# Background projection and close tasks split into single-matmul steps scheduled between the main products, with layer 1 PSUM evacuation deferred by one chunk

A Trainium2 kernel in raw Bass, reviewed for correctness before it was run.

## The reference

~~~python
import numpy as np
import jax
import jax.numpy as jnp
def _softmax(x, axis=-1):
    return jax.nn.softmax(x, axis=axis)
def _gelu(x):
    return jax.nn.gelu(x, approximate=True)
def _silu(x):
    return jax.nn.silu(x)
def _sigmoid(x):
    return jax.nn.sigmoid(x)
def _layernorm(x, axis=-1, eps=1e-05):
    m = jnp.mean(x, axis=axis, keepdims=True)
    v = jnp.var(x, axis=axis, keepdims=True)
    return (x - m) / jnp.sqrt(v + eps)
def _scatter_add(tgt, idx, src, axis=0):
    return tgt.at[idx].add(src)
def _segment_sum(src, seg, n):
    return jax.ops.segment_sum(src, seg, n)
kernel_name = 'mk_xattn_seq_d2_seqx_r4_21ef65'
def setup_inputs(seed: int=0):
    np.random.seed(seed)
    _w = jnp.asarray
    def _rec_inputs():
        import jax
        import jax.numpy as jnp
        _rk = jax.random.key(seed)
        x = -0.000719 + 1.001 * jax.random.normal(jax.random.fold_in(_rk, 1), (4, 512, 320), jnp.float32)
        _lenS = 512 - jax.random.randint(jax.random.fold_in(_rk, 7), (4,), 0, max(1, 512 // 4) + 1, jnp.int32)
        _lenS2 = 1024 - jax.random.randint(jax.random.fold_in(_rk, 8), (4,), 0, max(1, 1024 // 4) + 1, jnp.int32)
        _ctx_2048P = jax.random.normal(jax.random.fold_in(_rk, 11), (4, 16, 512), jnp.float32)
        _ctx_2048c = jax.random.dirichlet(jax.random.fold_in(_rk, 511), 0.3 * jnp.ones((16,), jnp.float32), (4, 1024))
        _ctx_2048t = jnp.einsum('bsk,bkd->bsd', _ctx_2048c, _ctx_2048P)
        _ctx_2048t = _ctx_2048t * jax.lax.rsqrt(jnp.mean(jnp.square(_ctx_2048t)) + 1e-12) * 0.953939
        ctx_2048 = 0.00257118 + 0.99863 * (_ctx_2048t + 0.3 * jax.random.normal(jax.random.fold_in(_rk, 611), (4, 1024, 512), jnp.float32))
        fside_S_0 = jax.random.uniform(jax.random.fold_in(_rk, 12), (512,), jnp.float32, 0.0, 0.999706)
        return (x, ctx_2048, fside_S_0)
    x, ctx_2048, fside_S_0 = _rec_inputs()
    def _L0_xattn_setup():
        import jax, jax.numpy as jnp
        import numpy as np
        HEADS = 20
        NUM_TOKENS = 4
        IP_SCALE = 1.0
        SEM_SCALE = 0.5
        RESCALE = 1.0
        EPS = 1e-12
        def _l2norm(x, axis=-1):
            n = jnp.sqrt(jnp.sum(x * x, axis=axis, keepdims=True))
            return x / jnp.maximum(n, EPS)
        key = jax.random.key(seed)
        ks = jax.random.split(key, 10)
        B, S, C = (2, 256, 320)
        T, E = (81, 512)
        inp = {'hidden_states': jax.random.normal(ks[0], (B, S, C), jnp.float32), 'encoder_hidden_states': jax.random.normal(ks[1], (B, T, E), jnp.float32), 'spatial_mask': jax.random.uniform(ks[2], (S,), jnp.float32), 'W_q': jax.random.normal(ks[3], (C, C), jnp.float32) * C ** (-0.5), 'W_k': jax.random.normal(ks[4], (E, C), jnp.float32) * E ** (-0.5), 'W_v': jax.random.normal(ks[5], (E, C), jnp.float32) * E ** (-0.5), 'W_k_ip': jax.random.normal(ks[6], (E, C), jnp.float32) * E ** (-0.5), 'W_v_ip': jax.random.normal(ks[7], (E, C), jnp.float32) * E ** (-0.5), 'W_out': jax.random.normal(ks[8], (C, C), jnp.float32) * C ** (-0.5), 'b_out': jnp.zeros((C,), jnp.float32)}
        return inp
    _L0_xattn_all = _L0_xattn_setup()
    _L0_xattn_in = {k: v for k, v in _L0_xattn_all.items() if k in ('W_q', 'W_k', 'W_v', 'W_k_ip', 'W_v_ip', 'W_out', 'b_out')}
    del _L0_xattn_all
    def _L1_xattn_setup():
        import jax, jax.numpy as jnp
        import numpy as np
        NUM_HEADS = 20
        TEXT_LEN = 77
        IP_SCALE = 1.0
        def _attend(q, k, v, sm_scale):
            scores = jnp.einsum('bhsd,bhld->bhsl', q, k) * sm_scale
            probs = jax.nn.softmax(scores, axis=-1)
            return jnp.einsum('bhsl,bhld->bhsd', probs, v)
        def _split_heads(x, h):
            b, s, c = x.shape
            return x.reshape(b, s, h, c // h).transpose(0, 2, 1, 3)
        def _merge_heads(x):
            b, h, s, d = x.shape
            return x.transpose(0, 2, 1, 3).reshape(b, s, h * d)
        key = jax.random.key(seed)
        ks = jax.random.split(key, 8)
        B, S, C, CC, L = (8, 1024, 320, 512, TEXT_LEN + 4)
        sd_q = 1.0 / np.sqrt(C)
        sd_kv = 1.0 / np.sqrt(CC)
        return {'hidden_states': jax.random.normal(ks[0], (B, S, C), jnp.float32), 'encoder_hidden_states': jax.random.normal(ks[1], (B, L, CC), jnp.float32), 'Wq': jax.random.normal(ks[2], (C, C), jnp.float32) * sd_q, 'Wk': jax.random.normal(ks[3], (C, CC), jnp.float32) * sd_kv, 'Wv': jax.random.normal(ks[4], (C, CC), jnp.float32) * sd_kv, 'Wk_ip': jax.random.normal(ks[5], (C, CC), jnp.float32) * sd_kv, 'Wv_ip': jax.random.normal(ks[6], (C, CC), jnp.float32) * sd_kv, 'Wo': jax.random.normal(ks[7], (C, C), jnp.float32) * sd_q, 'bo': jnp.zeros((C,), jnp.float32)}
    _L1_xattn_all = _L1_xattn_setup()
    _L1_xattn_in = {k: v for k, v in _L1_xattn_all.items() if k in ('Wq', 'Wk', 'Wv', 'Wk_ip', 'Wv_ip', 'Wo', 'bo')}
    del _L1_xattn_all
    return {'x': x, 'ctx_2048': ctx_2048, 'fside_S_0': fside_S_0, 'L0_xattn_W_q': _L0_xattn_in['W_q'], 'L0_xattn_W_k': _L0_xattn_in['W_k'], 'L0_xattn_W_v': _L0_xattn_in['W_v'], 'L0_xattn_W_k_ip': _L0_xattn_in['W_k_ip'], 'L0_xattn_W_v_ip': _L0_xattn_in['W_v_ip'], 'L0_xattn_W_out': _L0_xattn_in['W_out'], 'L0_xattn_b_out': _L0_xattn_in['b_out'], 'L1_xattn_Wq': _L1_xattn_in['Wq'], 'L1_xattn_Wk': _L1_xattn_in['Wk'], 'L1_xattn_Wv': _L1_xattn_in['Wv'], 'L1_xattn_Wk_ip': _L1_xattn_in['Wk_ip'], 'L1_xattn_Wv_ip': _L1_xattn_in['Wv_ip'], 'L1_xattn_Wo': _L1_xattn_in['Wo'], 'L1_xattn_bo': _L1_xattn_in['bo']}
def reference(x, ctx_2048, fside_S_0, L0_xattn_W_q, L0_xattn_W_k, L0_xattn_W_v, L0_xattn_W_k_ip, L0_xattn_W_v_ip, L0_xattn_W_out, L0_xattn_b_out, L1_xattn_Wq, L1_xattn_Wk, L1_xattn_Wv, L1_xattn_Wk_ip, L1_xattn_Wv_ip, L1_xattn_Wo, L1_xattn_bo):
    import jax
    import jax.numpy as jnp
    def _L0_xattn_ref(hidden_states, encoder_hidden_states, spatial_mask, W_q, W_k, W_v, W_k_ip, W_v_ip, W_out, b_out):
        import jax, jax.numpy as jnp
        import numpy as np
        HEADS = 20
        NUM_TOKENS = 4
        IP_SCALE = 1.0
        SEM_SCALE = 0.5
        RESCALE = 1.0
        EPS = 1e-12
        def _l2norm(x, axis=-1):
            n = jnp.sqrt(jnp.sum(x * x, axis=axis, keepdims=True))
            return x / jnp.maximum(n, EPS)
        B, S, C = hidden_states.shape
        H = HEADS
        Dh = C // H
        attn_scale = Dh ** (-0.5)
        residual = hidden_states
        text_ehs = encoder_hidden_states[:, :-NUM_TOKENS]
        ip_ehs = encoder_hidden_states[:, -NUM_TOKENS:]
        def heads(x):
            return x.reshape(B, -1, H, Dh).transpose(0, 2, 1, 3)
        q = heads(hidden_states @ W_q)
        k_t = heads(text_ehs @ W_k)
        v_t = heads(text_ehs @ W_v)
        scores_t = jnp.einsum('bhsd,bhtd->bhst', q, k_t) * attn_scale
        probs_t = jax.nn.softmax(scores_t, axis=-1)
        text_out = jnp.einsum('bhst,bhtd->bhsd', probs_t, v_t)
        text_out = text_out.transpose(0, 2, 1, 3).reshape(B, S, C)
        k_ip = heads(ip_ehs @ W_k_ip)
        v_ip = heads(ip_ehs @ W_v_ip)
        attn_scores = jnp.einsum('bhsd,bhnd->bhsn', q, k_ip) * attn_scale
        qsem = jnp.einsum('bhst,bte->bhse', probs_t, text_ehs)
        qsem = _l2norm(qsem)
        ip_n = _l2norm(ip_ehs)
        sem = jnp.einsum('bhse,bne->bhsn', qsem, ip_n)
        sem = jax.lax.stop_gradient(sem)
        fused = attn_scores + SEM_SCALE * sem
        probs_ip = jax.nn.softmax(fused, axis=-1)
        probs_ip = probs_ip * spatial_mask[None, None, :, None]
        ip_out = jnp.einsum('bhsn,bhnd->bhsd', probs_ip, v_ip)
        ip_out = ip_out.transpose(0, 2, 1, 3).reshape(B, S, C)
        out = text_out + IP_SCALE * ip_out
        out = out @ W_out + b_out
        out = out + residual
        return out / RESCALE
    def _L1_xattn_ref(hidden_states, encoder_hidden_states, Wq, Wk, Wv, Wk_ip, Wv_ip, Wo, bo):
        import jax, jax.numpy as jnp
        import numpy as np
        NUM_HEADS = 20
        TEXT_LEN = 77
        IP_SCALE = 1.0
        def _attend(q, k, v, sm_scale):
            scores = jnp.einsum('bhsd,bhld->bhsl', q, k) * sm_scale
            probs = jax.nn.softmax(scores, axis=-1)
            return jnp.einsum('bhsl,bhld->bhsd', probs, v)
        def _split_heads(x, h):
            b, s, c = x.shape
            return x.reshape(b, s, h, c // h).transpose(0, 2, 1, 3)
        def _merge_heads(x):
            b, h, s, d = x.shape
            return x.transpose(0, 2, 1, 3).reshape(b, s, h * d)
        residual = hidden_states
        B, S, C = hidden_states.shape
        H = NUM_HEADS
        D = C // H
        sm_scale = 1.0 / jnp.sqrt(jnp.asarray(D, hidden_states.dtype))
        text = encoder_hidden_states[:, :TEXT_LEN, :]
        ip = encoder_hidden_states[:, TEXT_LEN:, :]
        q = _split_heads(hidden_states @ Wq.T, H)
        k = _split_heads(text @ Wk.T, H)
        v = _split_heads(text @ Wv.T, H)
        out_text = _merge_heads(_attend(q, k, v, sm_scale))
        k_ip = _split_heads(ip @ Wk_ip.T, H)
        v_ip = _split_heads(ip @ Wv_ip.T, H)
        out_ip = _merge_heads(_attend(q, k_ip, v_ip, sm_scale))
        out = out_text + IP_SCALE * out_ip
        out = out @ Wo.T + bo
        return out + residual
    x = _L0_xattn_ref(x, ctx_2048, fside_S_0, L0_xattn_W_q, L0_xattn_W_k, L0_xattn_W_v, L0_xattn_W_k_ip, L0_xattn_W_v_ip, L0_xattn_W_out, L0_xattn_b_out)
    x = _L1_xattn_ref(x, ctx_2048, L1_xattn_Wq, L1_xattn_Wk, L1_xattn_Wv, L1_xattn_Wk_ip, L1_xattn_Wv_ip, L1_xattn_Wo, L1_xattn_bo)
    return x
_drawn_inputs = setup_inputs
def setup_inputs(seed=0):
    import zlib
    import numpy as np
    out = dict(_drawn_inputs(seed))
    spreads = {'L0_xattn_b_out': (0.0, 0.1), 'L1_xattn_bo': (0.0, 0.1)}
    factors = {}
    for name, (base, spread) in spreads.items():
        noise = np.random.default_rng([zlib.crc32(name.encode()), seed]).standard_normal(out[name].shape)
        drawn = base * np.exp(spread * noise) if base else spread * noise
        out[name] = jnp.asarray(drawn.astype(out[name].dtype))
    for name, factor in factors.items():
        out[name] = (out[name] * factor).astype(out[name].dtype)
    return out
~~~

## The kernel before

This version passed the check below.

Parts that the change does not touch are left out, as marked.

~~~python
from collections import deque
from contextlib import ExitStack
from functools import partial
import concourse.bass as bass
from concourse import mybir
ALU = mybir.AluOpType
ACT = mybir.ActivationFunctionType
F32 = mybir.dt.float32
F32R = mybir.dt.float32r
BF16 = mybir.dt.bfloat16
AX_X = mybir.AxisListType.X
P = 128
HEADS = 20
GROUP = 2
RING = 4
LOOK_MAX = 2
LOOK_LOAD = 3
IP = 4
TEXT1 = 77
EPS = 1e-12
SEM_SCALE = 0.5
ORDER = [(0, 0), (0, 1), (1, 0), (0, 2), (1, 1), (0, 3), (1, 2), (1, 3)]
Q_PARTS = (0, 0, 0, 1, 1, 2)
K_PARTS = (0, 1, 2, 0, 1, 0)
VCOLS = 41
CTX_COL = 16
SUM_COL = 32
AHEAD = 3
P_SLOTS = AHEAD + 1
LOW_LAG = 1
E_SLOTS = 3
# ... lines 32 to 37 left out
class Bank:
    def __init__(self, tensor):
        self.tensor, self.free = tensor, []
    def __getitem__(self, key):
        return self.tensor[key]
class Queues:
    def __init__(self):
        self.q = {name: [] for name in ("pe", "act", "dve", "pool", "sp")}
        self.seen = {name: {} for name in self.q}
    def put(self, engine, fn, waits=(), sig=None, by=1):
        seen = self.seen[engine]
        need = {}
        for w in waits:
            if w is not None and seen.get(w[0], 0) < w[1]:
                need[w[0]] = max(need.get(w[0], 0), w[1])
# ... lines 53 to 63 left out
def cross_attention_pair(nc, a, out):
    D = a["xT"].shape[1]
    B, SQ = a["xT"].shape[0], a["xT"].shape[2]
    E, T = a["ctxT"].shape[1], a["ctxT"].shape[2]
    DH = D // HEADS
    SCALE = float(DH) ** -0.5
    NM = -(-D // P)
    NE = E // P
    NT = T // P
    ST = SQ // P
    HS = HEADS * ST
    TEXT0 = T - IP
    NG = HEADS // GROUP
# ... lines 77 to 79 left out
    with ctx:
        def sb(name, shape, dt=F32):
            return ctx.enter_context(nc.sbuf_tensor(name, shape, dt))
        def bank(name):
            return Bank(ctx.enter_context(nc.psum_tensor(name, [P, 512], F32)))
        def sem(name):
            return Sem(ctx.enter_context(nc.semaphore(name)))
        def scratch(name, shape, dt):
            return nc.dram_tensor(name, shape, dt, kind="Internal").ap()
# ... lines 89 to 118 left out
        MR = GROUP * ST
# ... lines 120 to 154 left out
        spare = bank("spare")
        s_const = sem("s_const")
        s_mem = sem("s_mem")
        s_x = sem("s_x")
        s_ctx = sem("s_ctx")
        s_wq = sem("s_wq")
        s_w = sem("s_w")
        s_tok = [sem(f"s_tok{i}") for i in range(2)]
        s_ring = [sem(f"s_ring{i}") for i in range(RING)]
        s_ring_v = [sem(f"s_ring_v{i}") for i in range(RING)]
        s_rows = [sem(f"s_rows{i}") for i in range(RING)]
        s_scr = [sem(f"s_scr{i}") for i in range(2)]
        s_part = [sem(f"s_part{i}") for i in range(2)]
        s_vout = [sem(f"s_vout{i}") for i in range(2)]
        s_res = [sem(f"s_res{i}") for i in range(1)]
        s_xout = [sem(f"s_xout{i}") for i in range(1)]
        s_score = sem("s_score")
        s_exp = sem("s_exp")
        s_lo = sem("s_lo")
        s_lo_pool = sem("s_lo_pool")
        s_main = sem("s_main")
        s_acc = sem("s_acc")
        s_text = sem("s_text")
        s_sq = sem("s_sq")
        s_av = sem("s_av")
        s_bg = sem("s_bg")
        s_dve = sem("s_dve")
        s_pool = sem("s_pool")
        s_act = sem("s_act")
        qs = Queues()
        put = qs.put
        def dve(fn, *waits):
            return put("dve", fn, waits, s_dve)
        def pool(fn, *waits):
            return put("pool", fn, waits, s_pool)
        def act(fn, *waits):
            return put("act", fn, waits, s_act)
        def dma(dst, src, s, *waits):
            return put("sp", partial(nc.sync.dma_start, dst, src), waits, s, 16)
        bg_banks = deque([spare, av0, *acc])
        def take():
            bg_banks.rotate(-1)
            return bg_banks[0]
        def bg_mm(bg, fns, *waits):
            for fn in fns[:-1]:
                put("pe", fn, (*waits, *bg.free))
            return put("pe", fns[-1], (*waits, *bg.free), s_bg)
        def bg_read(bg, fn, *waits):
            t = dve(fn, *waits)
            bg.free = [t]
            return t
        state = {"ring_used": [None] * RING, "x1": [None] * B, "x_in": None, "ctx_t": None,
                 "w_q": None, "w": None, "part": 0, "vst": 0,
                 "part_out": [None, None], "v_out": [None, None],
                 "scr_read": [(), ()], "qk_done": [(), ()], "v_done": [(), ()], "v_block": [None, None]}
        later = deque()
        now = [0]
        def settle():
            while later:
                later.popleft()[1]()
        def project(u):
            layer, b = ORDER[u]
            par = u % 2
            tasks = []
            box = {}
            def loads():
                src = a["xT"][b] if layer == 0 else x1_scr[b]
                for m in range(NM):
                    box["x"] = dma(x_in[0:mw[m], m, :], src[P * m:P * m + mw[m], :], s_x,
                                   state["x_in"], *( [state["x1"][b]] if layer else []))
                    box["wq"] = dma(w_q[0:mw[m], m, :], a[f"wq{layer}"][P * m:P * m + mw[m], :], s_wq,
                                    state["w_q"])
                box["ctx"] = dma(ctx_t[:], a["ctxT"][b].rearrange("(c p) t -> p c t", p=P), s_ctx,
                                 state["ctx_t"])
                dma(w_text[:, :, 0:D], a[f"wk{layer}"].rearrange("(c p) n -> p c n", p=P), s_w, state["w"])
                box["wk"] = dma(w_ip[:], a[f"wkip{layer}"].rearrange("(c p) n -> p c n", p=P), s_w, state["w"])
            tasks.append(loads)
            def split3(bg, w, n, dst):
                while len(later) > 1:
                    later.popleft()[1]()
                i = state["part"] % 2
                state["part"] += 1
                f, r, h = part_f[0:w, i, 0:n], part_r[0:w, i, 0:n], part_bf[0:w, i, :, 0:n]
                t = bg_read(bg, partial(nc.vector.tensor_copy, f, bg[0:w, 0:n]), (s_bg, s_bg.value), state["part_out"][i])
                t = dve(partial(nc.vector.tensor_copy, h[:, 0, :], f), t)
                t = pool(partial(nc.gpsimd.tensor_tensor, r, f, h[:, 0, :], ALU.subtract), t)
                def lower():
                    t1 = dve(partial(nc.vector.tensor_copy, h[:, 1, :], r), t)
                    t1 = pool(partial(nc.gpsimd.tensor_tensor, h[:, 2, :], r, h[:, 1, :], ALU.subtract), t1)
                    state["part_out"][i] = put("sp", partial(nc.sync.dma_start, dst, h),
                                               (t1, *state["scr_read"][par]), s_part[i], 16)
                    state["qk_done"][par] = tuple(x for x in state["part_out"] if x)
                later.append((now[0] + 2, lower))
            def q_task(m):
                def go():
                    w, bg = mw[m], take()
                    bg_mm(bg, [partial(nc.tensor.matmul, bg[0:w, 0:SQ], w_q[0:mw[k], k, P * m:P * m + w],
                                                   x_in[0:mw[k], k, :], start=(k == 0), stop=(k == NM - 1))
                           for k in range(NM)], box["x"], box["wq"])
                    state["x_in"] = state["w_q"] = (s_bg, s_bg.value)
                    split3(bg, w, SQ, q_scr[par, :, P * m:P * m + w, :].rearrange("j p t -> p j t"))
                return go
            tasks += [q_task(m) for m in range(NM)]
            def k_task(m, half):
                def go():
                    w, bg = mw[m], take()
                    t0 = half * 512
                    edge = (TEXT0 if layer == 0 else TEXT1) - t0
                    edge = max(0, min(512, edge))
                    fns = []
                    for wt, lo, hi in ((w_text, 0, edge), (w_ip, edge, 512)):
                        if layer == 1 or True:
                            for k in range(NE):
                                if hi > lo:
                                    fns.append(partial(nc.tensor.matmul, bg[0:w, lo:hi], wt[:, k, P * m:P * m + w], ctx_t[:, k, t0 + lo:t0 + hi],
                                        start=(k == 0), stop=(k == NE - 1)))
                    bg_mm(bg, fns, box["ctx"], box["wk"])
                    state["w"] = state["ctx_t"] = (s_bg, s_bg.value)
                    split3(bg, w, 512, k_scr[par, :, P * m:P * m + w, t0:t0 + 512].rearrange("j p t -> p j t"))
                return go
            tasks += [k_task(m, half) for m in range(NM) for half in range(T // 512)]
            def v_loads():
                dma(w_text[:, :, 0:D], a[f"wv{layer}"].rearrange("(c p) n -> p c n", p=P), s_w, state["w"])
                box["wv"] = dma(w_ip[:], a[f"wvip{layer}"].rearrange("(c p) n -> p c n", p=P), s_w, state["w"])
            tasks.append(v_loads)
            ip_cols = ctx_t[:, :, T - IP:T]
            def ip_norm():
                t = dve(partial(nc.vector.tensor_tensor, ip_sq[:], ip_cols, ip_cols, ALU.mult), box["ctx"])
                bg = take()
                bg_mm(bg, [partial(nc.tensor.matmul, bg[:, 0:IP], ones[:], ip_sq[:, k, :],
                                               start=(k == 0), stop=(k == NE - 1)) for k in range(NE)], t, t_mem)
                t = bg_read(bg, partial(nc.vector.tensor_copy, ip_n[:, 0, :], bg[:, 0:IP]), (s_bg, s_bg.value))
                box["root"] = act(partial(nc.scalar.activation, ip_n[:, 1, :], ip_n[:, 0, :], ACT.Sqrt), t)
            def ip_scale():
                t = dve(partial(nc.vector.tensor_scalar, ip_n[:, 0, :], ip_n[:, 1, :], EPS, None, ALU.max), box["root"])
                t = dve(partial(nc.vector.reciprocal, ip_n[:, 1, :], ip_n[:, 0, :]), t)
                box["ipn"] = dve(partial(nc.vector.tensor_tensor, w_text[:, :, D:D + IP], ip_cols, ip_n[:, 1:2, :].broadcast_to([P, NE, IP]), ALU.mult),
                    t, state["w"])
            def ip_values():
                t = dve(partial(nc.vector.tensor_copy, ip_rep[:], ip_cols.rearrange("p c (o n) -> p c o n", o=1).broadcast_to([P, NE, HEADS, IP])),
                    box["ctx"])
                bg = take()
                bg_mm(bg, [partial(nc.tensor.matmul, bg[0:HEADS * IP, 0:D],
                                               ip_rep[:, k, :, :].rearrange("p h n -> p (h n)"), w_ip[:, k, :],
                                               start=(k == 0), stop=(k == NE - 1)) for k in range(NE)],
                      t, box["wv"])
                state["v_block"][par] = bg_read(bg, partial(nc.vector.tensor_tensor, v_block[:, par, :], bg[0:HEADS * IP, 0:D], head_block[:], ALU.mult),
                    (s_bg, s_bg.value), t_const)
                state["w"] = state["ctx_t"] = (s_bg, s_bg.value)
            if layer == 0:
                tasks += [ip_norm, ip_values, ip_scale]
            def v_task(blk):
                def go():
                    text = layer == 0 or blk == NT
                    c = 0 if blk == NT else blk
                    w = TEXT1 if blk == NT else P
                    n = D + IP if layer == 0 else D
                    bg = take()
                    wt = w_text if text else w_ip
                    bg_mm(bg, [partial(nc.tensor.matmul, bg[0:w, 0:n], ctx_t[:, k, c * P:c * P + w], wt[:, k, 0:n],
                                                   start=(k == 0), stop=(k == NE - 1)) for k in range(NE)],
                          box["ctx"], box["wv"], box.get("ipn"))
                    state["w"] = state["ctx_t"] = (s_bg, s_bg.value)
                    i = state["vst"] % 2
                    state["vst"] += 1
                    f, st = v_f[0:w, i, :], v_stage[0:w, i, :, :]
                    vf = f[:, 0:D].rearrange("p (h d) -> p h d", d=DH)
                    stf = v_stage.bitcast(F32)[0:w, i, :, :]
                    free = state["v_out"][i]
                    one = ip_rows if layer == 1 and blk == 0 else ones_col
                    t = bg_read(bg, partial(nc.vector.tensor_scalar, f[:, 0:n], bg[0:w, 0:n], one[0:w, 0:1], None, ALU.mult),
                                (s_bg, s_bg.value), free, t_const, t_mem)
                    t1 = dve(partial(nc.vector.tensor_copy, st[:, :, 0:DH], vf), t)
                    t2 = dve(partial(nc.vector.tensor_copy, st[:, :, 2 * DH:2 * DH + 1], one[0:w, 0:1].rearrange("p (a b) -> p a b", a=1).broadcast_to([w, HEADS, 1])), free)
                    t3 = pool(partial(nc.gpsimd.tensor_tensor, st[:, :, DH:2 * DH], vf, stf[:, :, 0:DH], ALU.subtract), t1)
                    cols = 2 * DH + 1
                    if layer == 0:
                        ctx_ip = f[:, D:D + IP].rearrange("p (a n) -> p a n", a=1).broadcast_to([w, HEADS, IP])
                        t2 = dve(partial(nc.vector.tensor_copy, st[:, :, cols:cols + IP], ctx_ip), t)
                        t2 = dve(partial(nc.vector.tensor_tensor, st[:, :, cols + IP:cols + 2 * IP], ctx_ip,
                                                           stf[:, :, cols:cols + IP], ALU.subtract), t2)
                        cols += 2 * IP
                    state["v_out"][i] = put("sp", partial(nc.sync.dma_start, v_scr[par, blk, 0:w, :].rearrange("p (h v) -> p h v", v=VCOLS)[:, :, 0:cols], stf[:, :, 0:cols]),
                        (t2, t3, *state["scr_read"][par]), s_vout[i], 16)
                    state["v_done"][par] = tuple(x for x in state["v_out"] if x)
                return go
            tasks += [v_task(blk) for blk in range(NT if layer == 0 else NT + 1)]
            return tasks
        def load_qk(g):
            u, gi = divmod(g, NG)
            layer, par, slot = ORDER[u][0], u % 2, g % RING
            h0 = gi * GROUP
            w = (state["ring_used"][slot], *state["qk_done"][par])
            for j in range(GROUP):
                dma(k_ring[96:102, slot, j, :], row_const[:, layer, :], s_ring[slot], t_row_const, *w)
            for i in range(6):
                rows = slice(DH * i, DH * i + DH)
                dma(k_ring[rows, slot, :, :],
                    k_scr[par, K_PARTS[i], h0 * DH:(h0 + GROUP) * DH, :].rearrange("(h d) t -> d h t", d=DH),
                    s_ring[slot], *w)
                t = dma(q_ring[rows, slot, :, :],
                        q_scr[par, Q_PARTS[i], h0 * DH:(h0 + GROUP) * DH, :].rearrange("(h d) t -> d h t", d=DH),
                        s_ring[slot], *w)
            ring_ready[g] = t
            state["scr_read"][par] = (*state["scr_read"][par][-2 * RING:], t)
        def load_v(g):
            u, gi = divmod(g, NG)
            layer, par, slot = ORDER[u][0], u % 2, g % RING
            h0 = gi * GROUP
            w = (state["ring_used"][slot], *state["v_done"][par])
            cols = slice(h0 * VCOLS, (h0 + GROUP) * VCOLS)
            if layer == 0:
# ... lines 367 to 380 left out
        def maxima(g):
# ... lines 382 to 384 left out
            last = {}
            def half_task(j, st, half):
                def go():
                    bg = take()
# ... lines 389 to 392 left out
                    mp = max_parts[:, gp, j, st, :]
                    def top(i, lo, hi):
                        return bg_read(bg, partial(nc.vector.tensor_reduce, mp[:, i:i + 1], bg[:, lo:hi], AX_X, ALU.max), ready)
                    if layer == 0:
# ... lines 397 to 452 left out
        def close(u):
# ... lines 454 to 497 left out
            def fuse_probs():
# ... lines 499 to 502 left out
                n2s = n2.rearrange("p (s h) -> p s h", h=HEADS)
                t = dve(partial(nc.vector.tensor_tensor, n2s, n2s, mask_s[:].rearrange("p (s o) -> p s o", o=1).broadcast_to([P, ST, HEADS]), ALU.mult),
                    t, t_const)
                box["probs"] = dve(partial(nc.vector.tensor_tensor, fu, fu, bc(n2, IP), ALU.mult), t)
            def probs_rows():
                bg = take()
                bg_mm(bg, [partial(nc.tensor.transpose, bg[0:HEADS * IP, st * P:(st + 1) * P],
                                                    fused[:, st * HEADS * IP:(st + 1) * HEADS * IP], ident[:])
                       for st in range(ST)], box["probs"], t_const)
                box["pt"] = bg_read(bg, partial(nc.vector.tensor_copy, probs_t, bg[0:HEADS * IP, :]), (s_bg, s_bg.value))
            if layer == 0:
                tasks += [fuse, fuse_exp, fuse_probs, probs_rows]
            def turn(m):
                def go():
                    w, bg = mw[m], take()
                    fl = [attn[:, st, :, :].rearrange("p h d -> p (h d)")[:, P * m:P * m + w] for st in range(ST)]
                    if layer == 0:
                        fns = [partial(nc.tensor.matmul, bg[0:w, :], v_block[:, par, P * m:P * m + w], probs_t,
                                                  start=True, stop=True)]
                        fns += [partial(nc.tensor.matmul, bg[0:w, st * P:(st + 1) * P], fl[st], ident[:],
                                                          start=False, stop=True, skip_group_check=True)
                                for st in range(ST)]
                        bg_mm(bg, fns, box["attn"], box["pt"], state["v_block"][par], t_const)
                    else:
                        bg_mm(bg, [partial(nc.tensor.transpose, bg[0:w, st * P:(st + 1) * P], fl[st], ident[:])
                               for st in range(ST)], box["attn"], t_const)
                    box["o"] = bg_read(bg, partial(nc.vector.tensor_copy, o_t[0:w, m, :], bg[0:w, :]), (s_bg, s_bg.value))
                return go
            tasks += [turn(m) for m in range(NM)]
            def finish(m):
                def go():
                    w, i, bg = mw[m], 0, take()
                    src = a["xT"][b] if layer == 0 else x1_scr[b]
                    r = put("sp", partial(nc.sync.dma_start, x_res[0:w, i, :], src[P * m:P * m + w, :]),
                            (fin_free[i], state["x1"][b] if layer else None), s_res[i], 16)
                    bg_mm(bg, [partial(nc.tensor.matmul, bg[0:w, :], w_o[layer][0:mw[k], k, P * m:P * m + w],
                                                   o_t[0:mw[k], k, :], start=(k == 0), stop=(k == NM - 1))
                           for k in range(NM)], box["o"], t_const)
                    state["ctx_t"] = (s_bg, s_bg.value)
                    t = bg_read(bg, partial(nc.vector.scalar_tensor_tensor, x_out[0:w, i, :], bg[0:w, :], bias[0:w, layer, m:m + 1], x_res[0:w, i, :],
                        ALU.add, ALU.add), (s_bg, s_bg.value), r, xout_free[i])
                    fin_free[i] = t
                    dst = (x1_scr if layer == 0 else out)[b, P * m:P * m + w, :]
                    xout_free[i] = put("sp", partial(nc.sync.dma_start, dst, x_out[0:w, i, :]), (t,), s_xout[i], 16)
                    if layer == 0:
                        state["x1"][b] = xout_free[i]
                        x1_stores.setdefault(b, {})[i] = xout_free[i]
                return go
            tasks += [finish(m) for m in range(NM)]
            return tasks
        fin_free, xout_free, x1_stores = [None], [None], {}
        chunks = [(u, h, c) for u in range(units) for h in range(HEADS) for c in range(NT)]
        exp_done = {}
        lo_done = {}
        main_done = {}
        rows_free = [None, None]
        def rows_of(u, c):
            return P - IP if ORDER[u][0] == 0 and c == NT - 1 else P
        def scores(n):
            u, h, c = chunks[n]
            layer = ORDER[u][0]
            g, j = u * NG + h // GROUP, h % GROUP
            slot, kk = g % RING, rows_of(u, c)
            depth = 96 + 3 * (layer + 1)
            bank_s, ps, es = score[n % 2], n % P_SLOTS, n % E_SLOTS
            t = put("pe", partial(nc.tensor.matmul, bank_s[0:kk, :], k_ring[0:depth, slot, j, c * P:c * P + kk],
                                             q_ring[0:depth, slot, j, :], start=True, stop=True),
                    (ring_ready[g], rows_ready[g], exp_done.get(n - 2)), s_score)
            put("act", partial(nc.scalar.activation, prob[0:kk, es, :], bank_s[0:kk, :], ACT.Exp, scale=SCALE),
                (t, lo_done.get(n - E_SLOTS)))
            exp_done[n] = put("act", partial(nc.scalar.activation, prob_hi[0:kk, ps, :], bank_s[0:kk, :], ACT.Exp,
                                                            scale=SCALE),
                              (t, main_done.get(n - P_SLOTS)), s_exp)
        def low_part(n):
            u, h, c = chunks[n]
# ... lines 578 to 583 left out
        def products0(n, slot_hook):
# ... lines 585 to 589 left out
            for st in range(ST):
                cols = slice(st * P, (st + 1) * P)
                w = [exp_done[n], tok_ready[(b, c)]] + (acc[st].free if first else [])
                put("pe", partial(nc.tensor.matmul, acc[st][:, :], prob_hi[0:kk, ps, cols], tok_hi[0:kk, c, :],
                                             start=first, stop=False), w)
                put("pe", partial(nc.tensor.matmul, acc[st][:, :], prob_hi[0:kk, ps, cols], tok_lo[0:kk, c, :],
                                             start=False, stop=False))
                t = put("pe", partial(nc.tensor.matmul, acc[st][:, :], prob_lo[0:kk, ps, cols], tok_hi[0:kk, c, :],
                                                 start=False, stop=last), (lo_done[n],),
                        s_acc if last else None)
                if last:
                    ts = put("act", partial(nc.scalar.activation, squares[:, st % 2, :], acc[st][:, :], ACT.Square,
                        accum_out=sum_sq[:, u % 2, st, h:h + 1]), (t, (s_sq, s_sq.value - 1)), s_sq)
                    acc[st].free = [ts]
                slot_hook()
            for i, pr in enumerate((prob_hi, prob_lo)):
                t = put("pe", partial(nc.tensor.matmul, av0[0:VCOLS, :], v_ring[0:kk, slot, c, j * VCOLS:(j + 1) * VCOLS], pr[0:kk, ps, :],
                    start=(first and i == 0), stop=(last and i == 1)), (*av0.free, v_ready[g]),
                    s_main if i else None)
            main_done[n] = t
            tok_free[c] = t
            if last:
                t = put("act", partial(nc.scalar.activation, out_rows[0:VCOLS, h % 2, :], av0[0:VCOLS, :], ACT.Copy),
                        (t, rows_free[h % 2], t_mem), s_av)
                av0.free = [t]
                urgent.append((n + 1, lambda: turn_head(u, h, t)))
        def products1(n):
            u, h, c = chunks[n]
            g, j = u * NG + h // GROUP, h % GROUP
            slot, ps = g % RING, n % P_SLOTS
            first, last = c == 0, c == NT - 1
            image, text = acc[2 * (h % 2)], acc[1]
            M = 2 * DH + 1
            vc = slice(j * VCOLS, j * VCOLS + M)
            for i, pr in enumerate((prob_hi, prob_lo)):
                w = [v_ready[g], exp_done[n] if i == 0 else lo_done[n]]
                if first:
                    w += [*image.free, *text.free]
                    tt = put("pe", partial(nc.tensor.matmul, text[0:M, :], v_ring[0:TEXT1, slot, NT, vc],
                                           pr[0:TEXT1, ps, :], start=(i == 0), stop=(i == 1)), w, s_text)
                t = put("pe", partial(nc.tensor.matmul, image[0:M, :], v_ring[:, slot, c, vc], pr[:, ps, :],
                                      start=(first and i == 0), stop=(last and i == 1)), w, s_main if i else None)
            main_done[n] = t
            if first:
                text.free = [put("act", partial(nc.scalar.activation, out_rows[0:M, h % 2, :], text[0:M, :], ACT.Copy),
                                 (tt, rows_free[h % 2], t_mem), s_av)]
            if last:
                tb = put("act", partial(nc.scalar.activation, out_rows[64:64 + M, h % 2, :], image[0:M, :], ACT.Copy),
                         (t, rows_free[h % 2]), s_av)
                image.free = [tb]
                urgent.append((n + 3, lambda: turn_head(u, h, tb)))
        def turn_head(u, h, t):
            layer = ORDER[u][0]
            w = VCOLS if layer == 0 else 64 + 2 * DH + 1
            bg = take()
            bg_mm(bg, [partial(nc.tensor.transpose, bg[:, st * P:st * P + w], out_rows[0:w, h % 2, st * P:(st + 1) * P],
                                                ident[0:w, 0:w]) for st in range(ST)], t, t_const)
            rows_free[h % 2] = (s_bg, s_bg.value)
            src = bg[:, :].rearrange("p (s v) -> p s v", v=P)
            ready = (s_bg, s_bg.value)
            def add_parts(dst, lo, n):
                bg_read(bg, partial(nc.vector.tensor_reduce, heads_out[:, :, h, dst:dst + n],
                                    src[:, :, lo:lo + 2 * n].rearrange("p s (k d) -> p s d k", k=2),
                                    AX_X, ALU.add), ready, heads_read[0])
            add_parts(0, 0, DH)
            if layer == 0:
                add_parts(CTX_COL, 2 * DH + 1, IP)
                bg_read(bg, partial(nc.vector.tensor_copy, heads_out[:, :, h, SUM_COL:SUM_COL + 1],
                                    src[:, :, 2 * DH:2 * DH + 1]), ready, heads_read[0])
            else:
                add_parts(DH, 64, DH)
                bg_read(bg, partial(nc.vector.tensor_copy, heads_out[:, :, h, SUM_COL:SUM_COL + 2],
                                    src[:, :, 2 * DH:2 * DH + 65:64]), ready, heads_read[0])
        urgent = deque()
        c1 = [dma(ident[:], a["ident"], s_const), dma(head_block[:], a["head_block"], s_const),
              dma(row_const_f, a["row_const"], s_const), dma(ip_rows[:], a["ip_rows"], s_const),
              dma(mask_s[:], a["mask"], s_const)]
        for layer in range(2):
            for m in range(NM):
                c1.append(dma(w_o[layer][0:mw[m], m, :], a[f"wo{layer}"][P * m:P * m + mw[m], :], s_const))
                c1.append(dma(bias[0:mw[m], layer, m:m + 1], a[f"b{layer}"][P * m:P * m + mw[m], :], s_const))
        t_const = c1[-1]
        t_row_const = dve(partial(nc.vector.tensor_copy, row_const[:], row_const_f), t_const)
        put("dve", partial(nc.vector.memset, ones[:], 1.0), (), s_mem)
        put("dve", partial(nc.vector.memset, ones_col[:], 1.0), (), s_mem)
        t_mem = put("dve", partial(nc.vector.memset, out_rows[:], 0.0), (), s_mem)
        first_unit = project(0)
        for t in first_unit[:1 + NM + NM * (T // 512)]:
            t()
        settle()
        for g in range(LOOK_LOAD):
            load_qk(g)
        for c in range(2):
            load_tokens(ORDER[0][1], c)
        rest, top = first_unit[1 + NM + NM * (T // 512):], maxima(0)
        while rest or top:
            for queue in (rest[:1], top[:2]):
                for t in queue:
                    t()
            rest, top = rest[1:], top[2:]
        for c in range(2, NT):
            load_tokens(ORDER[0][1], c)
        for g in range(LOOK_LOAD):
            load_v(g)
        groups = units * NG
        per_group = GROUP * NT
        for n in range(AHEAD):
            scores(n)
            if n >= LOW_LAG:
                low_part(n - LOW_LAG)
        l0_units = [u for u in range(units) if ORDER[u][0] == 0]
        bgq, unit_q = deque(), deque()
        for g in range(groups):
            u, gi = divmod(g, NG)
            layer = ORDER[u][0]
            if gi == 0:
                bg_banks.clear()
                bg_banks.extend([spare] if layer == 0 else [spare, av0, acc[3]])
            if g + LOOK_LOAD < groups:
                settle()
                load_qk(g + LOOK_LOAD)
                load_v(g + LOOK_LOAD)
            if gi == 0:
                unit_q.clear()
                if u >= 1:
                    combine, *rest = close(u - 1)
                    urgent.append((now[0] + 3, combine))
                    unit_q.extend(rest)
                if u + 1 < units:
                    unit_q.extend(project(u + 1))
                per = -(-len(unit_q) // (NG - LOOK_LOAD))
            work = maxima(1) if g == 0 else []
            work += maxima(g + LOOK_MAX) if g + LOOK_MAX < groups else []
            mine = [unit_q.popleft() for _ in range(min(per, len(unit_q)))]
            for i in range(max(len(work), 1)):
                bgq.extend(work[i:i + 1])
                n = max(len(work), 1)
                bgq.extend(mine[len(mine) * i // n:len(mine) * (i + 1) // n])
            slots = per_group * (ST if layer == 0 else 1)
            total, done = len(bgq), [0, 0]
            def hook():
                done[0] += 1
                while later and later[0][0] <= now[0]:
                    later.popleft()[1]()
                if urgent and urgent[0][0] <= now[0]:
                    urgent.popleft()[1]()
                    if layer == 0:
                        return
                while bgq and done[1] < -(-total * done[0] // slots):
                    done[1] += 1
                    bgq.popleft()()
            for n in range(g * per_group, (g + 1) * per_group):
                now[0] = n
                if n + AHEAD < len(chunks):
                    scores(n + AHEAD)
                if layer == 1:
                    hook()
                if n + AHEAD - LOW_LAG < len(chunks):
                    low_part(n + AHEAD - LOW_LAG)
                if layer == 0:
                    products0(n, hook)
                else:
                    products1(n)
                _, h, c = chunks[n]
                if layer == 0 and h == HEADS - 1 and u != l0_units[-1]:
                    load_tokens(ORDER[l0_units[l0_units.index(u) + 1]][1], c)
            while bgq:
                bgq.popleft()()
            state["ring_used"][g % RING] = main_done[(g + 1) * per_group - 1]
        while urgent:
            urgent.popleft()[1]()
        for t in close(units - 1):
            t()
        qs.q["sp"].append(([x for x in xout_free], None, None, 0))
        block = ctx.enter_context(nc.Block())
        @block.tensor
        def _(e):
            qs.play("pe", e)
        @block.scalar
        def _(e):
            qs.play("act", e)
        @block.vector
# ... lines 772 to 784 left out
def kernel(**inputs):
# ... lines 786 to 790 left out
    B, S, D = x.shape
    T = c.shape[1]
# ... lines 793 to 813 left out
    aps = {k: nc.dram_tensor(f"in_{k}", v.shape, F32, kind="ExternalInput").ap() for k, v in arrays.items()}
    out = nc.dram_tensor("out_T", (B, D, S), F32, kind="ExternalOutput").ap()
# ... lines 816 to 819 left out
~~~

## The change

The background work (Q, K and V projections, layer 0 output turns and finishes) becomes generators that place one matmul per scheduling step, so that the tensor queue carries fewer long bursts of background matmuls between score and product matmuls. Step counts attached to the tasks let the hook spread them evenly over a group. In layer 1, the ScalarE copies of the text and image accumulators are issued one chunk later, so that ScalarE does not wait for products issued only just before. The text copy then shares `s_main`, and `s_text` is removed.

~~~diff
--- before.py
+++ after.py
@@ -173,9 +173,8 @@
         s_lo = sem("s_lo")
         s_lo_pool = sem("s_lo_pool")
         s_main = sem("s_main")
         s_acc = sem("s_acc")
-        s_text = sem("s_text")
         s_sq = sem("s_sq")
         s_av = sem("s_av")
         s_bg = sem("s_bg")
         s_dve = sem("s_dve")
@@ -198,8 +197,15 @@
         def bg_mm(bg, fns, *waits):
             for fn in fns[:-1]:
                 put("pe", fn, (*waits, *bg.free))
             return put("pe", fns[-1], (*waits, *bg.free), s_bg)
+        def bg_steps(bg, fns, *waits):
+            for fn in fns[:-1]:
+                put("pe", fn, (*waits, *bg.free))
+                yield
+            t = put("pe", fns[-1], (*waits, *bg.free), s_bg)
+            yield
+            return t
         def bg_read(bg, fn, *waits):
             t = dve(fn, *waits)
             bg.free = [t]
             return t
@@ -247,15 +253,15 @@
                 later.append((now[0] + 2, lower))
             def q_task(m):
                 def go():
                     w, bg = mw[m], take()
-                    bg_mm(bg, [partial(nc.tensor.matmul, bg[0:w, 0:SQ], w_q[0:mw[k], k, P * m:P * m + w],
+                    yield from bg_steps(bg, [partial(nc.tensor.matmul, bg[0:w, 0:SQ], w_q[0:mw[k], k, P * m:P * m + w],
                                                    x_in[0:mw[k], k, :], start=(k == 0), stop=(k == NM - 1))
                            for k in range(NM)], box["x"], box["wq"])
                     state["x_in"] = state["w_q"] = (s_bg, s_bg.value)
                     split3(bg, w, SQ, q_scr[par, :, P * m:P * m + w, :].rearrange("j p t -> p j t"))
                 return go
-            tasks += [q_task(m) for m in range(NM)]
+            tasks += [(NM + 1, q_task(m)) for m in range(NM)]
             def k_task(m, half):
                 def go():
                     w, bg = mw[m], take()
                     t0 = half * 512
@@ -267,13 +273,13 @@
                             for k in range(NE):
                                 if hi > lo:
                                     fns.append(partial(nc.tensor.matmul, bg[0:w, lo:hi], wt[:, k, P * m:P * m + w], ctx_t[:, k, t0 + lo:t0 + hi],
                                         start=(k == 0), stop=(k == NE - 1)))
-                    bg_mm(bg, fns, box["ctx"], box["wk"])
+                    yield from bg_steps(bg, fns, box["ctx"], box["wk"])
                     state["w"] = state["ctx_t"] = (s_bg, s_bg.value)
                     split3(bg, w, 512, k_scr[par, :, P * m:P * m + w, t0:t0 + 512].rearrange("j p t -> p j t"))
                 return go
-            tasks += [k_task(m, half) for m in range(NM) for half in range(T // 512)]
+            tasks += [(NE + 1, k_task(m, half)) for m in range(NM) for half in range(T // 512)]
             def v_loads():
                 dma(w_text[:, :, 0:D], a[f"wv{layer}"].rearrange("(c p) n -> p c n", p=P), s_w, state["w"])
                 box["wv"] = dma(w_ip[:], a[f"wvip{layer}"].rearrange("(c p) n -> p c n", p=P), s_w, state["w"])
             tasks.append(v_loads)
@@ -310,9 +316,9 @@
                     w = TEXT1 if blk == NT else P
                     n = D + IP if layer == 0 else D
                     bg = take()
                     wt = w_text if text else w_ip
-                    bg_mm(bg, [partial(nc.tensor.matmul, bg[0:w, 0:n], ctx_t[:, k, c * P:c * P + w], wt[:, k, 0:n],
+                    yield from bg_steps(bg, [partial(nc.tensor.matmul, bg[0:w, 0:n], ctx_t[:, k, c * P:c * P + w], wt[:, k, 0:n],
                                                    start=(k == 0), stop=(k == NE - 1)) for k in range(NE)],
                           box["ctx"], box["wv"], box.get("ipn"))
                     state["w"] = state["ctx_t"] = (s_bg, s_bg.value)
                     i = state["vst"] % 2
@@ -337,9 +343,9 @@
                     state["v_out"][i] = put("sp", partial(nc.sync.dma_start, v_scr[par, blk, 0:w, :].rearrange("p (h v) -> p h v", v=VCOLS)[:, :, 0:cols], stf[:, :, 0:cols]),
                         (t2, t3, *state["scr_read"][par]), s_vout[i], 16)
                     state["v_done"][par] = tuple(x for x in state["v_out"] if x)
                 return go
-            tasks += [v_task(blk) for blk in range(NT if layer == 0 else NT + 1)]
+            tasks += [(NE + 1, v_task(blk)) for blk in range(NT if layer == 0 else NT + 1)]
             return tasks
         def load_qk(g):
             u, gi = divmod(g, NG)
             layer, par, slot = ORDER[u][0], u % 2, g % RING
@@ -521,22 +527,24 @@
                                                   start=True, stop=True)]
                         fns += [partial(nc.tensor.matmul, bg[0:w, st * P:(st + 1) * P], fl[st], ident[:],
                                                           start=False, stop=True, skip_group_check=True)
                                 for st in range(ST)]
-                        bg_mm(bg, fns, box["attn"], box["pt"], state["v_block"][par], t_const)
+                        yield from bg_steps(bg, fns, box["attn"], box["pt"], state["v_block"][par], t_const)
                     else:
                         bg_mm(bg, [partial(nc.tensor.transpose, bg[0:w, st * P:(st + 1) * P], fl[st], ident[:])
                                for st in range(ST)], box["attn"], t_const)
                     box["o"] = bg_read(bg, partial(nc.vector.tensor_copy, o_t[0:w, m, :], bg[0:w, :]), (s_bg, s_bg.value))
                 return go
-            tasks += [turn(m) for m in range(NM)]
+            tasks += [(ST + 2 if layer == 0 else 1, turn(m)) for m in range(NM)]
             def finish(m):
                 def go():
                     w, i, bg = mw[m], 0, take()
                     src = a["xT"][b] if layer == 0 else x1_scr[b]
                     r = put("sp", partial(nc.sync.dma_start, x_res[0:w, i, :], src[P * m:P * m + w, :]),
                             (fin_free[i], state["x1"][b] if layer else None), s_res[i], 16)
-                    bg_mm(bg, [partial(nc.tensor.matmul, bg[0:w, :], w_o[layer][0:mw[k], k, P * m:P * m + w],
+                    yield
+                    yield
+                    yield from bg_steps(bg, [partial(nc.tensor.matmul, bg[0:w, :], w_o[layer][0:mw[k], k, P * m:P * m + w],
                                                    o_t[0:mw[k], k, :], start=(k == 0), stop=(k == NM - 1))
                            for k in range(NM)], box["o"], t_const)
                     state["ctx_t"] = (s_bg, s_bg.value)
                     t = bg_read(bg, partial(nc.vector.scalar_tensor_tensor, x_out[0:w, i, :], bg[0:w, :], bias[0:w, layer, m:m + 1], x_res[0:w, i, :],
@@ -547,9 +555,9 @@
                     if layer == 0:
                         state["x1"][b] = xout_free[i]
                         x1_stores.setdefault(b, {})[i] = xout_free[i]
                 return go
-            tasks += [finish(m) for m in range(NM)]
+            tasks += [(NM + 3, finish(m)) for m in range(NM)]
             return tasks
         fin_free, xout_free, x1_stores = [None], [None], {}
         chunks = [(u, h, c) for u in range(units) for h in range(HEADS) for c in range(NT)]
         exp_done = {}
@@ -612,8 +620,9 @@
                 t = put("act", partial(nc.scalar.activation, out_rows[0:VCOLS, h % 2, :], av0[0:VCOLS, :], ACT.Copy),
                         (t, rows_free[h % 2], t_mem), s_av)
                 av0.free = [t]
                 urgent.append((n + 1, lambda: turn_head(u, h, t)))
+        evac = deque()
         def products1(n):
             u, h, c = chunks[n]
             g, j = u * NG + h // GROUP, h % GROUP
             slot, ps = g % RING, n % P_SLOTS
@@ -624,19 +633,27 @@
             for i, pr in enumerate((prob_hi, prob_lo)):
                 w = [v_ready[g], exp_done[n] if i == 0 else lo_done[n]]
                 if first:
                     w += [*image.free, *text.free]
-                    tt = put("pe", partial(nc.tensor.matmul, text[0:M, :], v_ring[0:TEXT1, slot, NT, vc],
-                                           pr[0:TEXT1, ps, :], start=(i == 0), stop=(i == 1)), w, s_text)
+                    put("pe", partial(nc.tensor.matmul, text[0:M, :], v_ring[0:TEXT1, slot, NT, vc],
+                                           pr[0:TEXT1, ps, :], start=(i == 0), stop=(i == 1)), w)
                 t = put("pe", partial(nc.tensor.matmul, image[0:M, :], v_ring[:, slot, c, vc], pr[:, ps, :],
                                       start=(first and i == 0), stop=(last and i == 1)), w, s_main if i else None)
             main_done[n] = t
+            evac.append((n, first, last))
+            evacuate(n - 1)
+        def evacuate(n):
+            if not evac or evac[0][0] != n:
+                return
+            _, first, last = evac.popleft()
+            u, h, c = chunks[n]
+            image, text, M = acc[2 * (h % 2)], acc[1], 2 * DH + 1
             if first:
                 text.free = [put("act", partial(nc.scalar.activation, out_rows[0:M, h % 2, :], text[0:M, :], ACT.Copy),
-                                 (tt, rows_free[h % 2], t_mem), s_av)]
+                                 (main_done[n], rows_free[h % 2], t_mem), s_av)]
             if last:
                 tb = put("act", partial(nc.scalar.activation, out_rows[64:64 + M, h % 2, :], image[0:M, :], ACT.Copy),
-                         (t, rows_free[h % 2]), s_av)
+                         (main_done[n], rows_free[h % 2]), s_av)
                 image.free = [tb]
                 urgent.append((n + 3, lambda: turn_head(u, h, tb)))
         def turn_head(u, h, t):
             layer = ORDER[u][0]
@@ -660,8 +677,32 @@
                 add_parts(DH, 64, DH)
                 bg_read(bg, partial(nc.vector.tensor_copy, heads_out[:, :, h, SUM_COL:SUM_COL + 2],
                                     src[:, :, 2 * DH:2 * DH + 65:64]), ready, heads_read[0])
         urgent = deque()
+        bgq = deque()
+        current = []
+        def run_step():
+            if current:
+                if next(current[0], "end") == "end":
+                    current.clear()
+                return
+            if urgent and urgent[0][0] <= now[0]:
+                task = urgent.popleft()[1]
+            elif bgq:
+                task = bgq.popleft()
+                task = task[1] if isinstance(task, tuple) else task
+            else:
+                return
+            run = task()
+            if run is not None:
+                current.append(run)
+                run_step()
+        def run_all(*tasks):
+            bgq.extend(tasks)
+            while bgq or current:
+                run_step()
+        def steps_of(tasks):
+            return sum(t[0] if isinstance(t, tuple) else 1 for t in tasks)
         c1 = [dma(ident[:], a["ident"], s_const), dma(head_block[:], a["head_block"], s_const),
               dma(row_const_f, a["row_const"], s_const), dma(ip_rows[:], a["ip_rows"], s_const),
               dma(mask_s[:], a["mask"], s_const)]
         for layer in range(2):
@@ -673,20 +714,17 @@
         put("dve", partial(nc.vector.memset, ones[:], 1.0), (), s_mem)
         put("dve", partial(nc.vector.memset, ones_col[:], 1.0), (), s_mem)
         t_mem = put("dve", partial(nc.vector.memset, out_rows[:], 0.0), (), s_mem)
         first_unit = project(0)
-        for t in first_unit[:1 + NM + NM * (T // 512)]:
-            t()
+        run_all(*first_unit[:1 + NM + NM * (T // 512)])
         settle()
         for g in range(LOOK_LOAD):
             load_qk(g)
         for c in range(2):
             load_tokens(ORDER[0][1], c)
         rest, top = first_unit[1 + NM + NM * (T // 512):], maxima(0)
         while rest or top:
-            for queue in (rest[:1], top[:2]):
-                for t in queue:
-                    t()
+            run_all(*rest[:1], *top[:2])
             rest, top = rest[1:], top[2:]
         for c in range(2, NT):
             load_tokens(ORDER[0][1], c)
         for g in range(LOOK_LOAD):
@@ -697,9 +735,9 @@
             scores(n)
             if n >= LOW_LAG:
                 low_part(n - LOW_LAG)
         l0_units = [u for u in range(units) if ORDER[u][0] == 0]
-        bgq, unit_q = deque(), deque()
+        unit_q = deque()
         for g in range(groups):
             u, gi = divmod(g, NG)
             layer = ORDER[u][0]
             if gi == 0:
@@ -725,20 +763,20 @@
                 bgq.extend(work[i:i + 1])
                 n = max(len(work), 1)
                 bgq.extend(mine[len(mine) * i // n:len(mine) * (i + 1) // n])
             slots = per_group * (ST if layer == 0 else 1)
-            total, done = len(bgq), [0, 0]
+            total, done = steps_of(bgq), [0, 0]
             def hook():
                 done[0] += 1
                 while later and later[0][0] <= now[0]:
                     later.popleft()[1]()
-                if urgent and urgent[0][0] <= now[0]:
-                    urgent.popleft()[1]()
+                if urgent and urgent[0][0] <= now[0] and not current:
+                    run_step()
                     if layer == 0:
                         return
-                while bgq and done[1] < -(-total * done[0] // slots):
+                while (bgq or current) and done[1] < -(-total * done[0] // slots):
                     done[1] += 1
-                    bgq.popleft()()
+                    run_step()
             for n in range(g * per_group, (g + 1) * per_group):
                 now[0] = n
                 if n + AHEAD < len(chunks):
                     scores(n + AHEAD)
@@ -746,21 +784,22 @@
                     hook()
                 if n + AHEAD - LOW_LAG < len(chunks):
                     low_part(n + AHEAD - LOW_LAG)
                 if layer == 0:
+                    evacuate(n - 1)
                     products0(n, hook)
                 else:
                     products1(n)
                 _, h, c = chunks[n]
                 if layer == 0 and h == HEADS - 1 and u != l0_units[-1]:
                     load_tokens(ORDER[l0_units[l0_units.index(u) + 1]][1], c)
-            while bgq:
-                bgq.popleft()()
+            run_all()
             state["ring_used"][g % RING] = main_done[(g + 1) * per_group - 1]
+        evacuate(len(chunks) - 1)
+        now[0] += 4
         while urgent:
-            urgent.popleft()[1]()
-        for t in close(units - 1):
-            t()
+            run_step()
+        run_all(*close(units - 1))
         qs.q["sp"].append(([x for x in xout_free], None, None, 0))
         block = ctx.enter_context(nc.Block())
         @block.tensor
         def _(e):
~~~

## The check

The check is the build for the chip, then a run in the instruction-level simulator with its race detector on. The run must end, and the outputs must be finite and agree with the reference within bounds. The ways it can end:

A. it passes
B. a data race: two accesses to the same memory (SBUF, PSUM or DRAM) that nothing orders, a PSUM bank conflict among them
C. a semaphore race: a wait that different increments can meet, or an increment or clear that is not ordered with a wait and can change what the wait sees
D. deadlock or hang: instructions wait on each other for ever, whether the build finds the cycle, the simulator stops, or the run times out
E. NaN or inf turns up in an output or on the way
F. wrong values: finite, but they differ from the reference by more than the check allows
G. a read of memory that was never written or still holds another tile's data, or an access out of bounds
H. the build refuses the kernel: no space, an operand or instruction that the hardware rules do not allow, or a check of the builder such as low-precision accumulation
I. the chip stops the program with an error

## The review, before the run

**Generators and background banks.** While `current` is non-empty, `run_step` only advances that generator. The hook also refuses urgent work (`and not current`). So no second task can call `take()` on an open bank or raise `s_bg` between the last matmul of `bg_steps` and the reader's `(s_bg, s_bg.value)`. `run_all()` ends every group, so `bg_banks.clear()`, `settle()` and the ring loads never meet a half-finished task. Main products use other banks than the current background set. Safe.

**Step counts.** A K half that straddles the text/image edge has 2·NE+1 = 9 steps but is declared as NE+1 = 5. That only skews pacing, because `run_all()` drains the rest. A layer 1 `turn` has one step, as declared.

**`x_in`, `w_q`, `w`, `ctx_t`, `part`.** Their release tokens are set after the last step. The next loader is a later task in the same FIFO. `split3` still runs all but one pending `lower`, so two `part` slots suffice. Safe.

**`text` and `image` PSUM.** The text copy now waits on `main_done[n]`. That increment is on the second image matmul, issued after both text matmuls, and matmuls complete in program order (the Trainium skill, "TensorE: Matmul & The Clock Gate"). `text` is next written at the next head and `image` two heads later, and both `free` lists are refreshed before then. On a change to layer 0, `evacuate(n - 1)` precedes `products0(n, hook)`, so `acc[st].free` is current. Safe.

**`out_rows` and `rows_free`.** For a layer 1 head ending at chunk n, the head two later overwrites the slot from the evacuation issued at n+10. `turn_head` is eligible at n+3. A running task delays it by at most nine steps, at more than one step per chunk, and a group end cuts that short. Tight but covered.

**Deadlock.** The deferred copy waits on products already queued, and ScalarE's preceding `exp` needs no later product. The tail's `now[0] += 4` makes the last `turn_head` eligible, so `while urgent` ends.

**`heads_out`: least trust.** `turn_head` fills one head and `combine` from `close(u - 1)` consumes the unit. Only their FIFO order in `urgent` puts the last head first.

Before the change, `products1(n_last)` appended `(n_last + 3, turn_head)` itself. The next unit's `gi == 0` block then appended `(now[0] + 3, combine)` with `now[0] == n_last`. The times were equal and `turn_head` was ahead.

Now the last chunk of a layer 1 unit is only recorded in `evac`. The `gi == 0` block runs first and queues `(n_last + 3, combine)`. At chunk n_last+1, `evacuate(n - 1)` appends `(n_last + 3, turn_head)` behind it. `urgent.popleft()` at n_last+3 takes `combine` first, so head 19 has not been turned.

This hits units 2, 4 and 6. Unit 7 is safe because urgent work is drained before the final `close`. Layer 0 units are safe because `products0` appends `turn_head` immediately.

At unit 2's `combine`, head 19 of `heads_out` holds layer 0 columns from unit 1: 0–15, 16–19 and 32. Layer 1 needs 0–31 plus the two sums at 32 and 33. On partitions 6 to 127, columns 20–31 and 33 of that head have never been written; the visible memsets cover only `ones`, `ones_col` and `out_rows`. The simulator fills them with NaN. The image sum normalises the head, and the `wo` matmul mixes head 19 into every channel of batch 0.

No race report is expected. The late writes still carry `heads_read[0]`, which the omitted body of `combine` presumably sets, and the early reads follow older DVE writes. If `heads_out` were initialised elsewhere, the same fault could give finite stale values.

Chances: A 4%, B 7%, C 1%, D 3%, E 56%, F 18%, G 9%, H 2%, I 0%.

Forecast: E

## The result

The version read memory that it had not written, or went out of bounds.

~~~text
RuntimeError: Attempt to read data for sbuf tensor heads_out (id: 39) accessed memory that's partially uninitialized
~~~

## The repair

A later version passed the same check. Against the failing version:

~~~diff
--- before.py
+++ after.py
@@ -744,18 +744,19 @@
                 bg_banks.clear()
                 bg_banks.extend([spare] if layer == 0 else [spare, av0, acc[3]])
             if g + LOOK_LOAD < groups:
                 settle()
                 load_qk(g + LOOK_LOAD)
                 load_v(g + LOOK_LOAD)
             if gi == 0:
                 unit_q.clear()
                 if u >= 1:
+                    evacuate(g * per_group - 1)
                     combine, *rest = close(u - 1)
                     urgent.append((now[0] + 3, combine))
                     unit_q.extend(rest)
                 if u + 1 < units:
                     unit_q.extend(project(u + 1))
                 per = -(-len(unit_q) // (NG - LOOK_LOAD))
             work = maxima(1) if g == 0 else []
             work += maxima(g + LOOK_MAX) if g + LOOK_MAX < groups else []
             mine = [unit_q.popleft() for _ in range(min(per, len(unit_q)))]
~~~

## Why

**The fault.** In layer 1, `products1` used to append the head's turn itself when it placed the last chunk of a head. The change moved that append into `evacuate`, which runs one chunk later. The code at the start of the next unit, which queues `combine`, stayed where it was. At a unit's end the two appends therefore change places.

**Count for the first layer 1 unit.** T = 1024 gives `NT` = 8, so `per_group = GROUP * NT` is 16. With `NG` = 10, a unit has 160 chunks. `ORDER[2]` is `(1, 0)`, so unit 2 covers chunks 320 to 479.

1. At n = 479, `products1(479)` runs `evac.append((n, first, last))` and then `evacuate(n - 1)`, which is for 478. The last head's evacuation is only recorded.
2. Group 30 starts unit 3 with `now[0]` still 479. `urgent.append((now[0] + 3, combine))` queues `(482, combine)`.
3. At n = 480 the layer 0 branch runs `evacuate(n - 1)`. It issues the copy and appends `(482, turn_head)` behind `combine`.
4. `run_step` takes `urgent.popleft()`. `combine` stands at the head and falls due at 482, so it goes into the queues before head 19 of unit 2 has been turned.

**Why the message says "partially uninitialized".** `heads_out[:, :, h, ...]` has no unit index. Units 0 and 1 are layer 0. With DH = 16 they wrote columns 0–15, 16–19 and 32 of head 19. A layer 1 turn also fills columns 20–31 and 33. On partitions 6 to 127, no shown line had written those for head 19 by then. A layer 1 read of the whole tile meets some written bytes and some that never were.

The same order recurs at the ends of units 4 and 6. By then the late turn of unit 2 has filled columns 20–31 and 33, so the reads would meet stale values rather than unwritten ones. This was not run. Unit 7 is not affected: the final `evacuate`, and the `while urgent` drain after it, come before `close(units - 1)`. Layer 0 units are not affected either, because `products0` appends the turn itself.

**The repair.** The one added line, `evacuate(g * per_group - 1)`, stands before `combine, *rest = close(u - 1)`. For g = 30 it evacuates chunk 479, so `(482, turn_head)` enters `urgent` ahead of `(482, combine)`. That restores the order of the version before.

The later `evacuate(n - 1)` at n = 480 finds no matching entry and returns at `if not evac or evac[0][0] != n`, so nothing is issued twice. After a layer 0 unit `evac` is empty and the line does nothing.

This is a cure, not a silencing. It initialises nothing; it makes the producer precede the consumer at the ends of units 2, 4 and 6, the stale cases included. Its cost is that the ScalarE copy is no longer deferred at that one place. The diff holds no other changed line. The generators, the step counts, the removal of `s_text` and `now[0] += 4` stand unchanged in the version that passed.

**Not settled.** The body of `combine` is left out and the message does not name the reading instruction. That the reader is `combine` for unit 2 is inferred from the order above and from the repair.

## On a chip

Yes, it would do harm: the queue order is wrong in the program itself, so head 19 of unit 2 would be combined from whatever lay in the unwritten columns plus layer 0 leftovers, and units 4 and 6 from stale data. The `wo` matmul then mixes that head into every output channel of three batches, with no line shown that would report it. This rests on the code and was not run on a chip.

## The review in hindsight

The review found the cause but chose another letter: it forecast E, gave G 9%, and the result is G.

The deciding step was right. It compared the two appends at a unit's end, "queues `(n_last + 3, combine)`" and then "appends `(n_last + 3, turn_head)` behind it", and saw that FIFO order decides between them. It then counted which columns layer 0 had written and named 20–31 and 33 as never written, which fits the word "partially" in the message.

The step that went wrong comes after "The simulator fills them with NaN." From there it followed NaN through the normalisation and the `wo` matmul to the output. It assumed without checking that a read spanning written and unwritten bytes would go through. The run stopped at that read, before any value could spread. Its own sentence, "have never been written", already described a read of unwritten memory, the earliest point at which the fault could show.

Its findings that the PSUM banks and the tail drain held also fit the result: the repair left their code unchanged, and that version passed.

## What to carry to other kernels

When a change defers the step that queues a producer, find every place that queues its consumer and check the order again at unit and group boundaries, where setup code runs between two trips of the inner loop. A FIFO served from its head, as `urgent` is, runs its entries in the order of the appends whatever their due times; a later due time on the first entry also holds back those behind it. For a buffer shared by phases with different layouts, list which columns each phase writes: the first wrong read may hit unwritten bytes, while later ones may meet stale values that look valid.
